# A change to a kernel

A Trainium2 kernel in raw Bass. Each change is traced through the code before it is run; then its result is given, and at the end why.

## The inputs

The reference program's inputs, by name, type and shape:

~~~text
x: float32 [4, 64, 128, 128]
L0_conv_w_embed: float32 [64, 128]
L0_conv_g1: float32 [128]
L0_conv_b1: float32 [128]
L0_conv_w_qkv: float32 [128, 384]
L0_conv_conv_w0: float32 [64, 1, 3, 3]
L0_conv_conv_b0: float32 [64]
L0_conv_conv_w1: float32 [64, 1, 3, 3]
L0_conv_conv_b1: float32 [64]
L0_conv_w_proj: float32 [128, 128]
L0_conv_b_proj: float32 [128]
L0_conv_g2: float32 [128]
L0_conv_b2: float32 [128]
L0_conv_w_fc1: float32 [128, 512]
L0_conv_b_fc1: float32 [512]
L0_conv_w_fc2: float32 [512, 128]
L0_conv_b_fc2: float32 [128]
L0_conv_w_out: float32 [128, 64]
L0_ffn_router_w: float32 [128, 8]
L0_ffn_router_b: float32 [8]
L0_ffn_expert_w: float32 [8, 128, 128]
L0_ffn_expert_b: float32 [8, 128]
~~~

## The kernel

This version passes the check below. Parts that the changes do not touch are left out, as marked.

~~~python
from contextlib import ExitStack
import concourse.bass as bass
from concourse import mybir
F32 = mybir.dt.float32
FP16 = mybir.dt.float16
ALU = mybir.AluOpType
ACT = mybir.ActivationFunctionType
AX = mybir.AxisListType
P = 128
B, C0, H, W = 4, 64, 128, 128
C = 2 * C0
NBR = 2
HB = C // 2
NH = 4
D = HB // NH
SS = 4
WT = H * SS
NW = H // SS
TOK = H * W
KC = WT // P
# ... lines 21 to 26 stand in the diff
MAXROW = 96
MAXUNIT = 1024.0
G8 = 8
STEPS = B * C0 // G8
DMA = 16
# ... lines 32 to 38 left out
        before = [b * NW + (self.w if self.branch == br else NW * self.branch) for br in range(NBR)]
# ... lines 40 to 43 left out
        return self._quads + (self._k - back) // 4 + 1
# ... lines 45 to 59 stand in the diff
            c = s + ahead
# ... lines 61 to 65 left out
        self.P, self.nP = stage(3)
        self.L, self.nL = stage(2)
        self.M, self.nM = stage(1)
# ... lines 69 to 83 left out
def build(nc, x, w_embed, g1, b1, w_qkv, conv_w0, conv_b0, conv_w1, conv_b1, w_proj, b_proj, g2, b2,
          w_fc1, b_fc1, w_fc2, b_fc2, w_out, router_w, router_b, expert_w, expert_b, out):
    xn_d = nc.dram_tensor("xn_scratch", (B * C0, H, W), F32).ap()
    x2_d = nc.dram_tensor("x2_scratch", (B * C0, H, W), F32).ap()
    conv0_d = nc.dram_tensor("conv0_scratch", (B, NW, HB, WT), F32).ap()
    conv1_d = nc.dram_tensor("conv1_scratch", (B, NW, 2, HB, WT // 2), F32).ap()
    x_rows = x.rearrange("b c h m -> (b c) h m")
    out_rows = out.rearrange("b c h m -> (b c) h m")
    with ExitStack() as ctx:
        def sb(name, shape, dt=F32):
            return ctx.enter_context(nc.sbuf_tensor(name, shape, dt))
        def sem(name):
            return ctx.enter_context(nc.semaphore(name))
        imgT = sb("imgT", [P, TOK])
        att0 = sb("att0", [P, TOK])
        work = sb("work", [P, 12288])
        vaug = sb("vaug", [P, 4, KC, NH, 32])
        parts = sb("parts", [P, 2, 2, WT], FP16)
        o_sb = sb("o_sb", [P, WT])
        vT = [sb("vT0", [P, 66, 6]), sb("vT1", [P, 6, 66])]
        v_own = sb("v_own", [P, 256])
        cv_acc = sb("cv_acc", [P, 256])
        cv_tmp = sb("cv_tmp", [P, 256])
        cv_out = sb("cv_out", [P, 256])
# ... lines 108 to 117 stand in the diff
        mx = sb("mx", [P, 2, 32])
        mxh = sb("mxh", [P, U], FP16)
        mxb = sb("mxb", [2 * U, P], FP16)
# ... lines 121 to 123 left out
        mv = sb("mv", [P, 2, 8, 2])
        lnr = sb("lnr", [P, 2, 4, 8])
        konst = sb("konst", [P, 6, 8])
        G1, B1, G2, B2, BP, BF2 = (cols[:, i:i + 1] for i in range(6))
        BF1 = [cols[:, 10 + i:11 + i] for i in range(NF)]
        EPS6, EPS5, NHALF, NEG1 = (konst[:, i, :] for i in range(4))
        RANK = konst[:, 5, :]
        workb = work[:, :].bitcast(FP16)
        qcat = workb[:, 0:8192].rearrange("p (q j n) -> p q j n", q=CATQ, j=NH)
        kcat = workb[:, 8192:16384].rearrange("p (q j n) -> p q j n", q=CATQ, j=NH)
# ... lines 134 to 148 stand in the diff
        d_xT = work[:, 5120:7168].rearrange("p (q t m) -> p q t m", q=2, t=G8)
        d_ew = work[:, 7168:8192].rearrange("p (e m) -> p e m", e=E)
        d_eb = work[0:E * G8, 8192:9216].rearrange("p (t m) -> p t m", t=G8)
        d_gT = work[0:E * G8, 9216:9344]
# ... lines 153 to 164 stand in the diff
        s_w, s_fc, d_w = sem("weights"), sem("mlp_weights"), sem("expert_weights")
        n_ld = [sem(f"n_load{i}") for i in range(2)]
        n_st = [sem(f"n_written{i}") for i in range(2)]
        a_ld = [sem(f"a_load{i}") for i in range(4)]
# ... lines 169 to 175 stand in the diff
        SP_OWNS = {DMA: n_st + s_cat + [s_mrow, s_cvd0, s_cvd1] + c_st + d_st}
        s_qk, s_vt, s_vk = sem("qk_made"), sem("vT_made"), sem("v_by_key_made")
        s_mxt, s_sm, s_st = sem("max_turned"), sem("max_scores"), sem("scores")
        s_pv, s_ot, s_bt = sem("values_summed"), sem("out_turned"), sem("recip_spread")
        a_e, a_tr = sem("a_embedded"), sem("a_turned")
        c_h, c_t1, c_t2 = sem("c_h"), sem("c_turned"), sem("c_turned_back")
        c_f1, c_f2, c_y = sem("c_fc1"), sem("c_fc2"), sem("c_y")
        d_tr, d_lg, d_gt = sem("d_turned"), sem("d_logits"), sem("d_gates_turned")
# ... lines 184 to 191 stand in the diff
        s_vte, s_vke, s_mxe = sem("vT_stored"), sem("v_by_key_stored"), sem("max_stored")
        s_oev = sem("out_stored")
# ... lines 194 to 201 stand in the diff
        s_rw = sem("recip_widened")
        n_bn, n_mv, a_bn, a_mv = sem("n_stats"), sem("n_moments"), sem("a_stats"), sem("a_moments")
        c_bn, c_mv, d_bn, d_mv = sem("c_stats"), sem("c_moments"), sem("d_stats"), sem("d_moments")
# ... lines 205 to 218 stand in the diff
            eng.sem_inc(s_settled, 1)
        def phase_end(eng, n):
            settle(eng)
# ... lines 222 to 228 stand in the diff
                    eng.sem_inc(s, start)
# ... lines 230 to 242 left out
        def by_column(ap):
            return ap.rearrange("p (y m c) -> p m y c", y=SS, m=NW)
        @block.sync
        def _(sp):
            start_up(sp, SP_OWNS)
# ... lines 248 to 255 stand in the diff
                load(wqk[:, br, HB:P], w_qkv[:, C + HB * br:C + HB * br + HB])
                for a in range(2):
                    load(wv[:, br, a, HB * a:HB * a + HB], w_qkv[:, 2 * C + HB * br:2 * C + HB * br + HB])
# ... lines 259 to 283 left out
            for q in range(2):
                sp.wait_ge(n_st[q], DMA * (STEPS // 2 + 1))
# ... lines 286 to 298 stand in the diff
                        sp.wait_ge(s_cv, t.nL + 2)
                        settle(sp)
# ... lines 301 to 331 left out
                settle(sp)
                phase_end(sp, b * 3 + 3)
# ... lines 334 to 358 stand in the diff
                phase_end(sp, b * 3 + 4)
            def d_load(s, q):
# ... lines 361 to 369 stand in the diff
            sp.wait_ge(d_set, 1)
            settle(sp)
            for t in range(G8):
                sp.dma_start(d_eb[E * t:E * t + E, t, :], expert_b).then_inc(d_w, DMA)
            sp.dma_start(d_rb, router_b.rearrange("(o e) -> o e", o=1).broadcast_to([P, E])) \
                .then_inc(d_w, DMA)
            for q in range(2):
# ... lines 377 to 384 stand in the diff
                sp.wait_ge(d_st[q], DMA * (STEPS // 2 + 1))
                settle(sp)
        @block.tensor
        def _(pe):
            start_up(pe, PE_OWNS)
            phase_end(pe, 1)
            pe.wait_ge(s_w, DMA * n_weights)
# ... lines 392 to 415 stand in the diff
                    j, i = k // KC, k % KC
                    if k == 0:
                        pe.wait_ge(s_cat[t.M.q], DMA * CAT_DMAS * t.M.fills(0) + DMA)
                    pe.wait_ge(s_red, U * t.nM + k + 1)
# ... lines 420 to 439 left out
                def slot(t):
# ... lines 441 to 489 left out
                    if t.P:
                        pe.wait_ge(s_vte, t.nP + 2)
                        pe.wait_ge(s_mxe, t.nM + (1 if t.M else 0) + 1)
                        pe.wait_ge(s_vke, t.nP + 1)
                        for i in range(2):
                            mm = pe.transpose(X2[:, P * i:P * i + P], v_own[:, P * i:P * i + P], ident[:, :])
                        mm.then_inc(s_vk, 1)
# ... lines 497 to 580 stand in the diff
            start_up(act, ACT_OWNS)
            act.wait_ge(s_w, DMA * n_weights)
            act.mul(wqk[:, :, 0:HB], wqk[:, :, 0:HB], float(D) ** -0.5).then_inc(s_qs, 1)
            def n_step(cur, nxt):
                if cur:
                    act.wait_ge(n_rs, cur.i + 3)
                    act.wait_ge(n_st[cur.k], DMA * cur.fill)
# ... lines 588 to 590 left out
                    a.then_inc(n_nm, 1)
            lookahead(act, STEPS, 2, n_step)
            phase_end(act, 1)
            with act.Fori(0, B) as b:
                def a_step(cur, nxt):
                    if cur:
# ... lines 597 to 603 stand in the diff
                        act.wait_ge(s_pv, KC * t.nT + u // NH + 15)
                    act.wait_ge(s_st, U * t.nT + u + 65)
                    act.activation(probs[:, u % 8, :], ST[u % 2], ACT.Exp).then_inc(s_exp, 1)
                def slot(t):
# ... lines 608 to 633 left out
                    if t.T:
                        act.wait_ge(s_pv, KC * t.nT + KC + 16)
                        act.wait_ge(s_att, t.nT + 1)
                        act.copy(o_sb[:, :], O).then_inc(s_oev, 1)
                    if t.P:
                        act.wait_ge(s_vk, t.nP + 2)
                        act.wait_ge(s_pv, KC * (t.nP - 3) + 16)
                        act.copy(vaug[:, t.P.q, :, :, 0:D],
                                 X2[:, 0:KC * HB].rearrange("p (c j d) -> p c j d", c=KC, j=NH)) \
# ... lines 643 to 669 stand in the diff
                    for t in range(G8):
# ... lines 671 to 685 stand in the diff
            lookahead(act, STEPS, 2, d_step)
# ... lines 687 to 696 stand in the diff
            for e in range(E):
                dve.memset(konst[:, 5, e:e + 1], float(E - e))
            dve.drain().then_inc(s_set, 1)
            def moments(tiles, k, stats_sem, moments_sem, n):
                for t, tile in enumerate(tiles):
                    a = dve.bn_stats(stat[:, k, t, :], tile)
                a.then_inc(stats_sem, 1)
                dve.wait_ge(stats_sem, n + 1)
                settle(dve)
                for t in range(len(tiles)):
                    a = dve.bn_aggr(mv[:, k, t, :], stat[:, k, t, :])
                a.then_inc(moments_sem, 1)
            def n_step(cur, nxt):
                if nxt:
                    dve.wait_ge(n_ld[nxt.k], DMA * nxt.fill)
                    dve.wait_ge(n_rs, nxt.i + 1)
# ... lines 713 to 715 left out
            with dve.Fori(0, B) as b:
# ... lines 717 to 731 stand in the diff
                phase_end(dve, b * 3 + 2)
# ... lines 733 to 739 left out
                def slot(t):
# ... lines 741 to 763 left out
                    if t.M:
# ... lines 765 to 768 left out
                        dve.tensor_scalar(mxh[:, :], m[:, 0:U], 1 / MAXUNIT, None, ALU.mult).then_inc(s_mh, 1)
                        dve.wait_ge(s_mh, t.nM + 1)
                        dve.scalar_tensor_tensor(out=m[:, U:2 * U], in0=mxh[:, :], scalar=-MAXUNIT, in1=m[:, 0:U],
                                                 op0=ALU.mult, op1=ALU.add).then_inc(s_mxs, 1)
                    if t.P:
                        dve.wait_ge(s_hb, t.nP + 1)
                        dve.tensor_tensor(parts[:, t.P.q % 2, 1, :], X0, parts[:, t.P.q % 2, 0, :], ALU.subtract) \
# ... lines 776 to 805 stand in the diff
            def spread(v):
                return v.unsqueeze(2).broadcast_to([P, G8, E])
# ... lines 808 to 810 left out
            def gating(j):
# ... lines 812 to 853 left out
                dve.wait_ge(d_gt, j.i + 1)
                dve.tensor_tensor(d_gate[:, j.k, :, :], oh1, oh2, ALU.add).then_inc(d_g, 1)
            def d_step(cur, nxt):
                if nxt:
                    dve.wait_ge(d_ld[nxt.k], DMA * nxt.fill)
# ... lines 859 to 884 stand in the diff
            lookahead(dve, STEPS, 2, d_step)
        @block.gpsimd
        def _(pool):
            start_up(pool, POOL_OWNS)
            pool.memset(ident[:, :], 0.0).then_inc(s_id, 1)
# ... lines 890 to 893 left out
            def ln_small(m, to, n, eps, step, steps_before, done):
                pool.tensor_tensor(to[:, 0, 0:n], m[:, 0:n, 1], eps[:, 0:n], ALU.add).then_inc(step, 1)
                pool.wait_ge(step, steps_before + 1)
                pool.tensor_tensor(to[:, 1, 0:n], to[:, 0, 0:n], NHALF[:, 0:n], ALU.pow).then_inc(step, 1)
                pool.wait_ge(step, steps_before + 2)
                pool.tensor_tensor(to[:, 2, 0:n], m[:, 0:n, 0], to[:, 1, 0:n], ALU.mult).then_inc(step, 1)
                pool.wait_ge(step, steps_before + 3)
                pool.tensor_tensor(to[:, 3, 0:n], to[:, 2, 0:n], NEG1[:, 0:n], ALU.mult).then_inc(done, 1)
            def n_step(cur, nxt):
                if nxt:
                    pool.wait_ge(n_mv, nxt.i + 1)
                    pool.wait_ge(n_nm, nxt.i + 1)
# ... lines 906 to 908 left out
            with pool.Fori(0, B) as b:
                def a_step(cur, nxt):
# ... lines 911 to 917 stand in the diff
                pool.memset(workb[PAIRS:MAXROW, 0:16384], 0.0)
# ... lines 919 to 921 left out
                def slot(t):
# ... lines 923 to 950 left out
                    else:
                        v = [z[:, :].rearrange("p (y m c) -> p y m c", y=SS, m=16) for z in (cv_acc, cv_tmp)]
                        ins = pool.tensor_tensor(cv_out[:, :].rearrange("p (m y c) -> p y m c", y=SS, m=16),
                                                 v[0], v[1], ALU.add)
# ... lines 955 to 973 stand in the diff
        "L0_conv_w_fc1", "L0_conv_b_fc1", "L0_conv_w_fc2", "L0_conv_b_fc2", "L0_conv_w_out", "L0_ffn_router_w",
# ... lines 975 to 989 left out
~~~

## The check

Each version is built for the chip and then run in the instruction-level simulator with its race detector on. The run must end, and the outputs must be finite and agree with the reference within bounds. A version can fail by a data race, a semaphore race, a deadlock, NaN or inf, wrong values, a read of memory that it has not written, or a refusal by the build. The simulator fills memory that was never written with NaN and refuses most reads of bytes that still belong to an earlier tile.

## Change 1, to the kernel above

~~~diff
--- before.py
+++ after.py
@@ -21,6 +21,7 @@
 FF = 4 * C
 NF = FF // P
 E = 8
+E_ACT = 4
 U = NH * KC
 CATQ = 4
 PAIRS = 4 * D
@@ -45,15 +46,18 @@
 class Step:
     def __init__(self, it, k, u):
         self.i, self.k, self.fill = u * it + k, k % u, it + k // u + 1
-def lookahead(eng, n, u, body):
-    body(None, Step(0, 0, u))
-    its = (n - 1) // u
+def stages(eng, n, u, depth, body):
+    def peeled(slots):
+        for s in slots:
+            body([Step(0, s + a, u) if 0 <= s + a < n else None for a in range(depth)])
+    its = (n - depth + 1) // u
+    peeled(range(1 - depth, 0))
     with eng.Fori(0, its) as it:
         for k in range(u):
-            body(Step(it, k, u), Step(it, k + 1, u))
-    for k in range(n - its * u):
-        last = k == n - its * u - 1
-        body(Step(its, k, u), None if last else Step(its, k + 1, u))
+            body([Step(it, k + a, u) for a in range(depth)])
+    peeled(range(its * u, n))
+def lookahead(eng, n, u, body):
+    stages(eng, n, u, 2, lambda steps: body(*steps))
 class Slot:
     def __init__(self, b, it, s, loop):
         def stage(ahead):
@@ -108,10 +112,10 @@
         wqk = sb("wqk", [P, NBR, P])
         wv = sb("wv", [P, NBR, 2, P])
         ident = sb("ident", [P, P])
-        wemb = sb("wemb", [C0, C])
+        wemb = sb("wemb", [P, 2, C])
         wpr = sb("wpr", [P, NBR, C])
         wprc = sb("wprc", [P, C])
-        wout = sb("wout", [P, C0])
+        wout = sb("wout", [P, P])
         cw = sb("cw", [P, NBR, 9])
         cb = sb("cb", [P, NBR])
         cols = sb("cols", [P, 10 + NF])
@@ -134,15 +138,15 @@
         probs = work[:, 8192:12288].rearrange("p (u n) -> p u n", u=8)
         rows_in = work[:, 0:2048].rearrange("p (q t m) -> p q t m", q=2, t=G8)
         rows_out = work[:, 2048:4096].rearrange("p (q t m) -> p q t m", q=2, t=G8)
-        xa = work[0:C0, 0:2048].rearrange("p (q n) -> p q n", q=4)
+        xa = work[:, 0:2048].rearrange("p (q n) -> p q n", q=4)
         ihat = work[:, 2048:3072].rearrange("p (q n) -> p q n", q=2)
-        cx = work[:, 0:3072].rearrange("p (t q n) -> p t q n", t=3, q=2)
-        cxo = work[0:C0, 3072:4096].rearrange("p (q n) -> p q n", q=2)
-        c_hT = work[:, 4096:5120].rearrange("p (q n) -> p q n", q=2)
-        c_nh, c_mT, c_hfin = work[:, 5120:5632], work[:, 5632:6144], work[:, 8192:8704]
-        c_g = work[:, 6144:8192].rearrange("p (f n) -> p f n", f=NF)
+        cx = work[:, 0:4096].rearrange("p (t q n) -> p t q n", t=2, q=4)
+        cxo = work[C0:P, 4096:5120].rearrange("p (q n) -> p q n", q=2)
+        c_hT = work[:, 5120:7168].rearrange("p (q n) -> p q n", q=4)
+        c_nh, c_mT, c_hfin = work[:, 7168:7680], work[:, 7680:8192], work[:, 8192:8704]
         fc1 = work[:, 8704:9216]
         fc2 = work[:, 9216:9728].rearrange("p (f n) -> p f n", f=NF)
+        c_g = work[:, 9728:11776].rearrange("p (f n) -> p f n", f=NF)
         d_x = work[:, 0:2048].rearrange("p (q t m) -> p q t m", q=2, t=G8)
         d_acc = work[:, 2048:4096].rearrange("p (q t m) -> p q t m", q=2, t=G8)
         d_xl = work[:, 4096:5120].rearrange("p (t m) -> p t m", t=G8)
@@ -153,12 +157,13 @@
         d_gate = work[:, 9344:9472].rearrange("p (q t e) -> p q t e", q=2, t=G8)
         d_t = work[:, 9472:9792].rearrange("p (i t e) -> p i t e", i=5, t=G8)
         d_s = work[:, 9792:9856].rearrange("p (i t) -> p i t", i=8)
+        d_scaled = imgT[:, 0:4096].rearrange("p (e u n) -> p e u n", e=8, u=4)
         d_rw, d_rb = work[:, 9856:9864], work[:, 9864:9872]
         ps = ctx.enter_context(nc.psum_tensor("ps", [P, 8, 512], F32))
         bank = [ps[:, i, :] for i in range(8)]
         SM, ST, O, X0, X1, X2 = bank[0:2], bank[2:4], bank[4], bank[5], bank[6], bank[7]
-        EA, TB = bank[0:2], bank[2:4]
-        CH, CT, CF, CM, CY = bank[0:2], bank[2], bank[3:5], bank[5], bank[6]
+        EA, TB = bank[0:4], bank[4:6]
+        CH, CT1, CT2, CF, CM, CY = bank[0], bank[1], bank[2], bank[3:5], bank[5], bank[6]
         DT, DL, DB, DY = bank[0:2], bank[2][:, 0:E * G8], bank[3], [ps[:, 4:6, :], ps[:, 6:8, :]]
         s_settled = sem("settled")
         s_phase = sem("phase")
@@ -169,7 +174,7 @@
         s_cat = [sem(f"cat_filled{i}") for i in range(CATQ)]
         s_mrow = sem("max_rows_filled")
         s_cvd0, s_cvd1 = sem("conv0_written"), sem("conv1_written")
-        c_ld = [sem(f"c_load{i}") for i in range(2)]
+        c_ld = [sem(f"c_load{i}") for i in range(4)]
         c_st = [sem(f"c_written{i}") for i in range(2)]
         d_ld = [sem(f"d_load{i}") for i in range(2)]
         d_st = [sem(f"d_written{i}") for i in range(2)]
@@ -184,8 +189,8 @@
         d_bm, d_y = sem("d_bias_made"), sem("d_experts")
         PE_OWNS = {1: [s_vk, s_bt, c_t2, c_f1, c_f2, c_y, d_tr, d_bm],
                    2: [s_mxt, a_tr, d_gt],
-                   4: [a_e],
-                   16: [s_pv, d_y],
+                   8: [a_e],
+                   16: [s_pv],
                    64: [s_st]}
         s_qs, s_exp = sem("q_scaled"), sem("exp_done")
         s_hb = sem("high_part")
@@ -194,8 +199,10 @@
         n_nm, a_ev = sem("n_normed"), sem("a_image")
         c_hs, c_gl, c_m = sem("c_h_stored"), sem("c_gelu"), sem("c_mlp_in")
         d_nm, d_xt, d_gte, d_e2 = sem("d_normed"), sem("d_xT"), sem("d_gT"), sem("d_exp")
-        ACT_OWNS = {1: [s_vte, s_vke, s_mxe, s_oev, c_m, d_xt, d_gte, d_e2],
-                    2: [s_exp, n_nm, a_ev, c_hs, c_gl, d_nm]}
+        d_sc = sem("d_experts_scaled")
+        ACT_OWNS = {1: [s_vte, s_vke, s_mxe, s_oev, d_xt, d_gte, d_e2],
+                    2: [s_exp, n_nm, a_ev, c_gl, d_nm],
+                    3: [d_sc]}
         s_dz, s_set, d_set = sem("zeros_set"), sem("constants_set"), sem("d_zeros_set")
         s_red, s_mh, s_mxs = sem("tile_max"), sem("max_high"), sem("max_split")
         s_lo, s_rec, s_att = sem("low_part"), sem("recip_done"), sem("att_stored")
@@ -205,14 +212,18 @@
         a_nm, c_nm, c_hf, c_xo = sem("a_normed"), sem("c_normed"), sem("c_sum"), sem("c_x_out")
         d_gs, d_df, d_g = sem("d_gate_step"), sem("d_logit_gap"), sem("d_gates")
         d_bi, d_ac, d_cb = sem("d_bias_added"), sem("d_expert_added"), sem("d_combined")
-        DVE_OWNS = {1: [s_lo, s_rec, s_att, c_xo, d_g, d_bi],
-                    2: [s_red, a_nm, c_nm, c_hf, d_cb]}
+        DVE_OWNS = {1: [s_lo, s_rec, s_att, c_m, c_hs, c_hf, c_xo, d_g, d_bi],
+                    2: [s_red, c_nm],
+                    4: [a_nm],
+                    3: [d_cb]}
         s_id, s_kset = sem("identity_set"), sem("fixed_rows_set")
         s_cv, s_cvc = sem("conv_done"), sem("conv_step")
         n_ln, n_rs, a_ln, a_rs = sem("n_ln_step"), sem("n_rstd"), sem("a_ln_step"), sem("a_rstd")
         c_ln, c_rs, d_ln, d_rs = sem("c_ln_step"), sem("c_rstd"), sem("d_ln_step"), sem("d_rstd")
+        d_sum, d_ps, d_out = sem("d_sum_step"), sem("d_partly_summed"), sem("d_summed")
         POOL_OWNS = {1: [s_cv],
-                     2: [n_rs, d_rs]}
+                     2: [n_rs, d_rs],
+                     3: [d_out]}
         block = ctx.enter_context(nc.Block())
         ENGINES = 5
         def settle(eng):
@@ -222,7 +233,7 @@
             eng.drain().then_inc(s_phase, 1)
             eng.wait_ge(s_phase, ENGINES * n)
             settle(eng)
-        n_weights = 37
+        n_weights = 38
         def start_up(eng, owns):
             for start, sems in owns.items():
                 for s in sems:
@@ -248,8 +259,9 @@
             def load(dst, src):
                 sp.dma_start(dst, src).then_inc(s_w, DMA)
             sp.wait_ge(s_set, 1)
-            load(wemb[:, :], w_embed)
-            load(wout[:, :], w_out)
+            for h in range(2):
+                load(wemb[C0 * h:C0 * h + C0, h, :], w_embed)
+            load(wout[:, C0:P], w_out)
             load(wprc[:, :], w_proj)
             for br in range(NBR):
                 load(wqk[:, br, 0:HB], w_qkv[:, HB * br:HB * br + HB])
@@ -286,13 +298,16 @@
                 settle(sp)
             phase_end(sp, 1)
             with sp.Fori(0, B) as b:
-                with sp.Fori(0, NW // 4) as it:
+                with sp.Fori(0, NW // 8) as it:
                     for q in range(4):
-                        i = it * 4 + q
-                        sp.wait_ge(a_e, b * NW + i + 1)
-                        settle(sp)
-                        sp.dma_start(xa[:, q, :], xn_d[bass.ds(b * C0, C0), bass.ds(i * SS, SS), :]
-                                     .rearrange("c y m -> c (y m)")).then_inc(a_ld[q], DMA)
+                        for h in range(2):
+                            i = it * 8 + 2 * q + h
+                            if h == 0:
+                                sp.wait_ge(a_e, b * NW + i + 2)
+                                settle(sp)
+                            sp.dma_start(xa[C0 * h:C0 * h + C0, q, :],
+                                         xn_d[bass.ds(b * C0, C0), bass.ds(i * SS, SS), :]
+                                         .rearrange("c y m -> c (y m)")).then_inc(a_ld[q], DMA)
                 phase_end(sp, b * 3 + 2)
                 def slot(t):
                     if t.L:
@@ -334,25 +349,25 @@
                 sp.dma_start(fc1, w_fc1).then_inc(s_fc, DMA)
                 sp.dma_start(fc2, w_fc2.rearrange("(f p) n -> p f n", p=P)).then_inc(s_fc, DMA)
                 def c_load(i, q):
-                    for t, src in enumerate((xn_d, x_rows)):
-                        sp.dma_start(cx[0:C0, t, q, :], src[bass.ds(b * C0, C0), bass.ds(i * SS, SS), :]
+                    for h, src in enumerate((xn_d, x_rows)):
+                        sp.dma_start(cx[C0 * h:C0 * h + C0, 0, q, :], src[bass.ds(b * C0, C0), bass.ds(i * SS, SS), :]
                                      .rearrange("c y m -> c (y m)")).then_inc(c_ld[q], DMA)
-                    sp.dma_start(cx[0:HB, 2, q, :], conv0_d[b, i]).then_inc(c_ld[q], DMA)
-                    sp.dma_start(cx[HB:P, 2, q, :].rearrange("p (a n) -> p a n", a=2),
+                    sp.dma_start(cx[0:HB, 1, q, :], conv0_d[b, i]).then_inc(c_ld[q], DMA)
+                    sp.dma_start(cx[HB:P, 1, q, :].rearrange("p (a n) -> p a n", a=2),
                                  conv1_d[b, i].rearrange("a c n -> c a n")).then_inc(c_ld[q], DMA)
                 def c_store(i, q):
                     sp.wait_ge(c_xo, b * NW + i + 2)
                     settle(sp)
                     sp.dma_start(x2_d[bass.ds(b * C0, C0), bass.ds(i * SS, SS), :].rearrange("c y m -> c (y m)"),
-                                 cxo[:, q, :]).then_inc(c_st[q], DMA)
-                for q in range(2):
+                                 cxo[:, q % 2, :]).then_inc(c_st[q % 2], DMA)
+                for q in range(4):
                     c_load(q, q)
-                with sp.Fori(0, NW // 2 - 1) as it:
-                    for q in range(2):
-                        c_store(it * 2 + q, q)
-                        c_load(it * 2 + q + 2, q)
-                for q in range(2):
-                    c_store(NW - 2 + q, q)
+                with sp.Fori(0, NW // 4 - 1) as it:
+                    for q in range(4):
+                        c_store(it * 4 + q, q)
+                        c_load(it * 4 + q + 4, q)
+                for q in range(4):
+                    c_store(NW - 4 + q, q)
                 for q in range(2):
                     sp.wait_ge(c_st[q], (b + 1) * (DMA * NW // 2) + DMA)
                     settle(sp)
@@ -361,9 +376,9 @@
                 sp.dma_start(d_x[:, q], x2_d[bass.ds(s * G8, G8)].rearrange("c h m -> h c m")) \
                     .then_inc(d_ld[q], DMA)
             def d_store(s, q):
-                sp.wait_ge(d_cb, G8 * (s + 1) + 2)
+                sp.wait_ge(d_out, G8 // 2 * (s + 1) + 3)
                 settle(sp)
-                sp.dma_start(out_rows[bass.ds(s * G8, G8)].rearrange("c h m -> h c m"), d_acc[:, q]) \
+                sp.dma_start(out_rows[bass.ds(s * G8, G8)].rearrange("c h w -> h c w"), d_acc[:, q]) \
                     .then_inc(d_st[q], DMA)
             sp.dma_start(d_rw, router_w).then_inc(d_w, DMA)
             sp.dma_start(d_ew, expert_w.rearrange("e d c -> d e c")).then_inc(d_w, DMA)
@@ -377,8 +392,10 @@
                 d_load(q, q)
             with sp.Fori(0, STEPS // 2 - 1) as it:
                 for q in range(2):
+                    sp.wait_ge(d_bi, 2 * (it * 2 + q) + 3)
+                    settle(sp)
+                    d_load(it * 2 + q + 2, q)
                     d_store(it * 2 + q, q)
-                    d_load(it * 2 + q + 2, q)
             for q in range(2):
                 d_store(STEPS - 2 + q, q)
             for q in range(2):
@@ -392,24 +409,25 @@
             pe.wait_ge(s_id, 2)
             pe.wait_ge(s_qs, 1)
             with pe.Fori(0, B) as b:
-                def a_step(cur, nxt):
-                    if nxt:
-                        n = b * NW + nxt.i
-                        pe.wait_ge(a_ld[nxt.k], DMA * (b * (NW // 4) + nxt.fill))
+                def a_step(steps):
+                    cur, _, new = steps
+                    if new:
+                        n = b * NW + new.i
+                        pe.wait_ge(a_ld[new.k // 2], 2 * DMA * (b * (NW // 8) + new.fill))
                         pe.wait_ge(a_nm, n + 1)
                         for t in range(4):
-                            mm = pe.matmul(EA[nxt.k % 2][:, P * t:P * t + P], xa[:, nxt.k, P * t:P * t + P],
-                                           wemb[:, :], start=True, stop=True)
+                            mm = pe.matmul(EA[new.k % 4][:, P * t:P * t + P], xa[:, new.k // 2, P * t:P * t + P],
+                                           wemb[:, new.k % 2, :], start=True, stop=True)
                         mm.then_inc(a_e, 1)
                     if cur:
                         n = b * NW + cur.i
-                        pe.wait_ge(a_nm, n + 3)
+                        pe.wait_ge(a_nm, n + 5)
                         pe.wait_ge(a_ev, n + 1)
                         for t in range(4):
                             mm = pe.transpose(TB[cur.k % 2][:, P * t:P * t + P],
                                               ihat[:, cur.k % 2, P * t:P * t + P], ident[:, :])
                         mm.then_inc(a_tr, 1)
-                lookahead(pe, NW, 4, a_step)
+                stages(pe, NW, 8, 3, a_step)
                 phase_end(pe, b * 3 + 2)
                 pe.wait_ge(s_kset, b + 1)
                 def scores_for_max(t, k):
@@ -497,84 +515,105 @@
                 pipeline(pe, b, slot)
                 phase_end(pe, b * 3 + 3)
                 pe.wait_ge(s_fc, (b + 1) * 2 * DMA)
-                def c_step(cur, nxt):
-                    if nxt:
-                        n = b * NW + nxt.i
-                        pe.wait_ge(c_ld[nxt.k], 4 * DMA * (b * (NW // 2) + nxt.fill))
-                        pe.wait_ge(c_hs, n + 1)
-                        terms = [(wemb[:, :], by_column(cx[0:C0, 0, nxt.k, :])),
-                                 (wpr[:, 0, :], att0[:, :].rearrange("p (m i x) -> p m i x", m=NW, i=NW)[:, :, nxt.i, :]),
-                                 (wpr[:, 1, :], by_column(imgT[:, bass.ds(nxt.i * WT, WT)])),
-                                 (wprc[:, :], cx[:, 2, nxt.k, :])]
-                        for m, (w, v) in enumerate(terms):
-                            mm = pe.matmul(CH[nxt.k], w, v, start=(m == 0), stop=(m == 3))
-                        mm.then_inc(c_h, 1)
-                    if cur:
-                        n = b * NW + cur.i
+                def c_step(steps):
+                    Y, M, N, A = steps
+                    if M:
+                        n = b * NW + M.i
                         pe.wait_ge(c_m, n + 2)
                         for f in range(NF):
                             pe.wait_ge(c_gl, NF * n + f + 1)
                             pe.matmul(CF[f % 2], fc1[:, P * f:P * f + P], c_mT, start=True, stop=True) \
                                 .then_inc(c_f1, 1)
-                    if nxt:
-                        n = b * NW + nxt.i
-                        pe.wait_ge(c_hs, n + 3)
+                    if Y:
+                        n = b * NW + Y.i
+                        pe.wait_ge(c_hf, n + 2)
+                        pe.wait_ge(c_xo, n + 1)
+                        pe.matmul(CY, wout[:, :], c_hfin, start=True, stop=True).then_inc(c_y, 1)
+                    if N:
+                        n = b * NW + N.i
+                        pe.wait_ge(c_nm, n + 3)
                         pe.wait_ge(c_m, n + 1)
                         for t in range(4):
-                            mm = pe.transpose(CT[:, P * t:P * t + P], c_hT[:, nxt.k, P * t:P * t + P], ident[:, :])
-                        mm.then_inc(c_t1, 1)
-                    if cur:
-                        n = b * NW + cur.i
-                        pe.wait_ge(c_hf, n + 2)
-                        for f in range(NF):
+                            mm = pe.transpose(CT2[:, P * t:P * t + P], c_nh[:, P * t:P * t + P], ident[:, :])
+                        mm.then_inc(c_t2, 1)
+                    if A:
+                        n = b * NW + A.i
+                        pe.wait_ge(c_ld[A.k], 4 * DMA * (b * (NW // 4) + A.fill))
+                        pe.wait_ge(c_hs, n + 1)
+                        terms = [(wemb[:, 0, :], by_column(cx[:, 0, A.k, :])),
+                                 (wpr[:, 0, :], att0[:, :].rearrange("p (m i x) -> p m i x", m=NW, i=NW)[:, :, A.i, :]),
+                                 (wpr[:, 1, :], by_column(imgT[:, bass.ds(A.i * WT, WT)])),
+                                 (wprc[:, :], cx[:, 1, A.k, :])]
+                        for m, (w, v) in enumerate(terms):
+                            mm = pe.matmul(CH, w, v, start=(m == 0), stop=(m == 3))
+                        mm.then_inc(c_h, 1)
+                    def second(fs):
+                        n = b * NW + M.i
+                        if fs[0] == 0:
+                            pe.wait_ge(c_hf, n + 1)
+                        for f in fs:
                             pe.wait_ge(c_gl, NF * n + f + 3)
                             mm = pe.matmul(CM, fc2[:, f, :], c_g[:, f, :], start=(f == 0), stop=(f == NF - 1))
-                        mm.then_inc(c_f2, 1)
-                    if nxt:
-                        pe.wait_ge(c_nm, b * NW + nxt.i + 3)
+                        if fs[-1] == NF - 1:
+                            mm.then_inc(c_f2, 1)
+                    if M:
+                        second([0, 1])
+                    if A:
+                        n = b * NW + A.i
+                        pe.wait_ge(c_hs, n + 2)
+                        pe.wait_ge(c_nm, n + 2)
                         for t in range(4):
-                            mm = pe.transpose(CT[:, P * t:P * t + P], c_nh[:, P * t:P * t + P], ident[:, :])
-                        mm.then_inc(c_t2, 1)
-                    if cur:
-                        n = b * NW + cur.i
-                        pe.wait_ge(c_hf, n + 3)
-                        pe.wait_ge(c_xo, n + 1)
-                        pe.matmul(CY[0:C0, :], wout[:, :], c_hfin, start=True, stop=True).then_inc(c_y, 1)
-                lookahead(pe, NW, 2, c_step)
+                            mm = pe.transpose(CT1[:, P * t:P * t + P], c_hT[:, A.k, P * t:P * t + P], ident[:, :])
+                        mm.then_inc(c_t1, 1)
+                    if M:
+                        second([2, 3])
+                stages(pe, NW, 4, 4, c_step)
                 phase_end(pe, b * 3 + 4)
             pe.wait_ge(d_w, DMA * (G8 + 3))
             def d_step(cur, nxt):
-                if nxt:
+                def turn():
                     pe.wait_ge(d_nm, nxt.i + 3)
                     pe.wait_ge(d_xt, 2 * nxt.i + 1)
                     for h in range(2):
                         for t in range(4):
                             mm = pe.transpose(DT[h][:, P * t:P * t + P], d_xl[:, 4 * h + t, :], ident[:, :])
                         mm.then_inc(d_tr, 1)
-                if nxt:
+                def logits():
                     pe.wait_ge(d_xt, 2 * nxt.i + 3)
                     pe.wait_ge(d_g, nxt.i + 1)
                     for t in range(G8):
                         mm = pe.matmul(DL[:, E * t:E * t + E], d_xT[:, nxt.k, t, :], d_rw, start=True, stop=True)
                     mm.then_inc(d_lg, 1)
+                def experts(ts):
+                    for t in ts:
+                        pe.wait_ge(d_cb, G8 * cur.i + t + 2)
+                        pe.wait_ge(d_sc, G8 * cur.i + t + 2)
+                        for h in range(2):
+                            mm = pe.matmul(DY[t % 2][:, h, :], d_xT[:, cur.k, t, :],
+                                           d_ew[:, 4 * h:4 * h + 4, :].rearrange("p e n -> p (e n)"),
+                                           start=True, stop=True)
+                        mm.then_inc(d_y, 1)
                 if cur:
                     pe.wait_ge(d_g, cur.i + 2)
                     pe.wait_ge(d_bi, 2 * cur.i + 1)
                     settle(pe)
                     pe.transpose(DB[0:E * G8, 0:P], d_gate[:, cur.k, :, :].rearrange("p t e -> p (t e)"),
                                  ident[:, :]).then_inc(d_gt, 1)
-                    for t in range(G8):
-                        if t < 2:
-                            pe.wait_ge(d_gte, cur.i + 2)
-                            pe.wait_ge(d_bi, 2 * cur.i + t + 1)
-                            pe.matmul(DB, d_gT, d_eb[:, 4 * t:4 * t + 4, :].rearrange("p t n -> p (t n)"),
-                                      start=True, stop=True).then_inc(d_bm, 1)
-                        pe.wait_ge(d_cb, G8 * cur.i + t + 1)
-                        for h in range(2):
-                            mm = pe.matmul(DY[t % 2][:, h, :], d_xT[:, cur.k, t, :],
-                                           d_ew[:, 4 * h:4 * h + 4, :].rearrange("p e n -> p (e n)"),
-                                           start=True, stop=True)
-                        mm.then_inc(d_y, 1)
+                    experts([0])
+                    for h in range(2):
+                        pe.wait_ge(d_gte, cur.i + 2)
+                        pe.wait_ge(d_bi, 2 * cur.i + h + 1)
+                        pe.matmul(DB, d_gT, d_eb[:, 4 * h:4 * h + 4, :].rearrange("p t n -> p (t n)"),
+                                  start=True, stop=True).then_inc(d_bm, 1)
+                        experts([1 + h])
+                if nxt:
+                    turn()
+                if cur:
+                    experts([3, 4, 5])
+                if nxt:
+                    logits()
+                if cur:
+                    experts([6, 7])
             lookahead(pe, STEPS, 2, d_step)
         @block.scalar
         def _(act):
@@ -597,7 +636,7 @@
                         act.wait_ge(a_tr, b * NW + cur.i + 3)
                         act.activation(imgT[:, bass.ds(cur.i * WT, WT)], TB[cur.k % 2], ACT.Identity,
                                        bias=B1, scale=G1).then_inc(a_ev, 1)
-                lookahead(act, NW, 4, a_step)
+                lookahead(act, NW, 8, a_step)
                 phase_end(act, b * 3 + 2)
                 def exponentials(t, u):
                     if u % NH == 0:
@@ -643,27 +682,31 @@
                             .then_inc(s_vke, 1)
                 pipeline(act, b, slot)
                 phase_end(act, b * 3 + 3)
-                def c_step(cur, nxt):
-                    if nxt:
-                        n = b * NW + nxt.i
-                        act.wait_ge(c_h, n + 1)
-                        act.wait_ge(c_hf, n + 1)
-                        act.activation(c_hT[:, nxt.k, :], CH[nxt.k], ACT.Identity, bias=BP, scale=1.0) \
-                            .then_inc(c_hs, 1)
-                    if cur:
-                        n = b * NW + cur.i
+                def c_step(steps):
+                    M = steps[1]
+                    if M:
+                        n = b * NW + M.i
                         act.wait_ge(c_f2, n + 1)
                         for f in range(NF):
                             act.wait_ge(c_f1, NF * n + f + 2)
                             act.activation(c_g[:, f, :], CF[f % 2], ACT.Gelu, bias=BF1[f]).then_inc(c_gl, 1)
-                    if nxt:
-                        n = b * NW + nxt.i
-                        act.wait_ge(c_t2, n + 2)
-                        act.wait_ge(c_f1, NF * n + 1)
-                        act.activation(c_mT, CT, ACT.Identity, bias=B2, scale=G2).then_inc(c_m, 1)
-                lookahead(act, NW, 2, c_step)
+                stages(act, NW, 4, 4, c_step)
                 phase_end(act, b * 3 + 4)
             def d_step(cur, nxt):
+                def scale(ts):
+                    for t in ts:
+                        act.wait_ge(d_y, G8 * cur.i + t + 1)
+                        act.wait_ge(d_out, G8 // 2 * cur.i + t // 2 + 2)
+                        for e in range(E_ACT):
+                            a = act.activation(d_scaled[:, e, t % 4, :],
+                                               DY[t % 2][:, e // 4, P * (e % 4):P * (e % 4) + P],
+                                               ACT.Copy, scale=d_gate[:, cur.k, t, e:e + 1])
+                        a.then_inc(d_sc, 1)
+                if cur:
+                    act.wait_ge(d_gt, cur.i + 3)
+                    act.wait_ge(d_bm, 2 * cur.i + 1)
+                    act.copy(d_gT, DB[0:E * G8, 0:P]).then_inc(d_gte, 1)
+                    scale([0, 1])
                 if nxt:
                     act.wait_ge(d_rs, nxt.i + 3)
                     act.wait_ge(d_tr, 2 * nxt.i + 1)
@@ -671,15 +714,15 @@
                         a = act.activation(d_xl[:, t, :], d_x[:, nxt.k, t, :], ACT.Identity,
                                            bias=lnr[:, nxt.k, 3, t:t + 1], scale=lnr[:, nxt.k, 1, t:t + 1])
                     a.then_inc(d_nm, 1)
+                if cur:
+                    scale([2, 3])
+                if nxt:
                     for h in range(2):
                         act.wait_ge(d_tr, 2 * nxt.i + h + 2)
-                        act.wait_ge(d_y, G8 * (nxt.i - 1) + 16)
                         act.copy(d_xT[:, nxt.k, 4 * h:4 * h + 4, :].rearrange("p t n -> p (t n)"), DT[h]) \
                             .then_inc(d_xt, 1)
                 if cur:
-                    act.wait_ge(d_gt, cur.i + 3)
-                    act.wait_ge(d_bm, 2 * cur.i + 1)
-                    act.copy(d_gT, DB[0:E * G8, 0:P]).then_inc(d_gte, 1)
+                    scale([4, 5, 6, 7])
                 if nxt:
                     act.wait_ge(d_df, nxt.i + 1)
                     act.activation(d_s[:, 1, :], d_s[:, 0, :], ACT.Exp).then_inc(d_e2, 1)
@@ -687,10 +730,10 @@
         @block.vector
         def _(dve):
             start_up(dve, DVE_OWNS)
-            for tile in (wpr, wv, vT[0], vT[1], vaug):
+            for tile in (wpr, wv, wemb, wout, vT[0], vT[1], vaug):
                 shape = tile.shape
                 dve.memset(tile[tuple(slice(None) for _ in shape)], 0.0).then_inc(s_dz, 1)
-            dve.wait_ge(s_dz, 5)
+            dve.wait_ge(s_dz, 7)
             dve.memset(vaug[:, :, :, :, D:D + 1], 1.0)
             for i, v in enumerate((1e-6, 1e-5, -0.5, -1.0, 0.0)):
                 dve.memset(konst[:, i, :], v)
@@ -717,15 +760,15 @@
                 def a_step(cur, nxt):
                     if nxt:
                         n = b * NW + nxt.i
-                        dve.wait_ge(a_e, n + 5)
-                        moments([EA[nxt.k % 2][:, P * t:P * t + P] for t in range(4)], nxt.k % 2, a_bn, a_mv, n)
+                        dve.wait_ge(a_e, n + 9)
+                        moments([EA[nxt.k % 4][:, P * t:P * t + P] for t in range(4)], nxt.k % 2, a_bn, a_mv, n)
                     if cur:
                         n = b * NW + cur.i
                         q = cur.k % 2
                         dve.wait_ge(a_rs, n + 1)
                         dve.wait_ge(a_tr, n + 1)
                         for t in range(4):
-                            a = dve.tensor_scalar(ihat[:, q, P * t:P * t + P], EA[q][:, P * t:P * t + P],
+                            a = dve.tensor_scalar(ihat[:, q, P * t:P * t + P], EA[cur.k % 4][:, P * t:P * t + P],
                                                   lnr[:, q, 1, t:t + 1], lnr[:, q, 3, t:t + 1], ALU.mult, ALU.add)
                         a.then_inc(a_nm, 1)
                 lookahead(dve, NW, 4, a_step)
@@ -776,30 +819,43 @@
                             .then_inc(s_lo, 1)
                 pipeline(dve, b, slot)
                 phase_end(dve, b * 3 + 3)
-                def c_step(cur, nxt):
-                    if nxt:
-                        n = b * NW + nxt.i
-                        dve.wait_ge(c_t1, n + 1)
-                        moments([CT[:, P * t:P * t + P] for t in range(4)], nxt.k, c_bn, c_mv, n)
+                def c_step(steps):
+                    Y, M, N, A = steps
+                    if N:
+                        n = b * NW + N.i
+                        q = N.k % 2
                         dve.wait_ge(c_rs, n + 1)
                         dve.wait_ge(c_t2, n + 1)
                         for t in range(4):
-                            a = dve.tensor_scalar(c_nh[:, P * t:P * t + P], CT[:, P * t:P * t + P],
-                                                  lnr[:, nxt.k, 1, t:t + 1], lnr[:, nxt.k, 3, t:t + 1],
+                            a = dve.tensor_scalar(c_nh[:, P * t:P * t + P], CT1[:, P * t:P * t + P],
+                                                  lnr[:, q, 1, t:t + 1], lnr[:, q, 3, t:t + 1],
                                                   ALU.mult, ALU.add)
                         a.then_inc(c_nm, 1)
-                    if cur:
-                        n = b * NW + cur.i
+                    if Y:
+                        n = b * NW + Y.i
+                        q = Y.k % 2
+                        dve.wait_ge(c_y, n + 2)
+                        dve.wait_ge(c_st[q], DMA * (b * (NW // 2) + 2 * Y.fill - 1 + Y.k // 2))
+                        dve.tensor_tensor(by_column(cxo[:, q, :]),
+                                          CY[C0:P, :].rearrange("p (m y c) -> p m y c", m=NW, y=SS),
+                                          by_column(cx[C0:P, 0, Y.k, :]), ALU.add).then_inc(c_xo, 1)
+                    if N:
+                        n = b * NW + N.i
+                        dve.wait_ge(c_t2, n + 2)
+                        dve.wait_ge(c_f1, NF * n + 1)
+                        dve.tensor_scalar(c_mT, CT2, G2, B2, ALU.mult, ALU.add).then_inc(c_m, 1)
+                    if A:
+                        n = b * NW + A.i
+                        dve.wait_ge(c_h, n + 1)
+                        dve.tensor_scalar(c_hT[:, A.k, :], CH, BP, None, ALU.add).then_inc(c_hs, 1)
+                        dve.wait_ge(c_t1, n + 1)
+                        moments([CT1[:, P * t:P * t + P] for t in range(4)], A.k % 2, c_bn, c_mv, n)
+                    if M:
+                        n = b * NW + M.i
                         dve.wait_ge(c_f2, n + 2)
-                        dve.wait_ge(c_y, n + 1)
-                        dve.scalar_tensor_tensor(out=c_hfin, in0=CM, scalar=BF2, in1=c_hT[:, cur.k, :],
+                        dve.scalar_tensor_tensor(out=c_hfin, in0=CM, scalar=BF2, in1=c_hT[:, M.k, :],
                                                  op0=ALU.add, op1=ALU.add).then_inc(c_hf, 1)
-                        dve.wait_ge(c_y, n + 2)
-                        dve.wait_ge(c_st[cur.k], DMA * (b * (NW // 2) + cur.fill))
-                        dve.tensor_tensor(by_column(cxo[:, cur.k, :]),
-                                          CY[0:C0, :].rearrange("p (m y c) -> p m y c", m=NW, y=SS),
-                                          by_column(cx[0:C0, 1, cur.k, :]), ALU.add).then_inc(c_xo, 1)
-                lookahead(dve, NW, 2, c_step)
+                stages(dve, NW, 4, 4, c_step)
                 phase_end(dve, b * 3 + 4)
             dve.memset(d_eb, 0.0).then_inc(d_set, 1)
             dve.wait_ge(d_w, DMA * (G8 + 3))
@@ -859,26 +915,31 @@
                     dve.wait_ge(d_rs, nxt.i + 1)
                     moments([d_x[:, nxt.k, t, :] for t in range(G8)], nxt.k, d_bn, d_mv, nxt.i)
                 if cur:
-                    dve.wait_ge(d_st[cur.k], DMA * cur.fill)
                     for t in range(G8):
-                        if t < 2:
-                            dve.wait_ge(d_bm, 2 * cur.i + t + 2)
-                            dve.tensor_tensor(d_acc[:, cur.k, 4 * t:4 * t + 4, :].rearrange("p t n -> p (t n)"), DB,
-                                              d_x[:, cur.k, 4 * t:4 * t + 4, :].rearrange("p t n -> p (t n)"),
+                        if t in (1, 2):
+                            h = t - 1
+                            dve.wait_ge(d_st[cur.k], DMA * cur.fill)
+                            dve.wait_ge(d_bm, 2 * cur.i + h + 2)
+                            dve.tensor_tensor(d_acc[:, cur.k, 4 * h:4 * h + 4, :].rearrange("p t n -> p (t n)"), DB,
+                                              d_x[:, cur.k, 4 * h:4 * h + 4, :].rearrange("p t n -> p (t n)"),
                                               ALU.add).then_inc(d_bi, 1)
-                        if t == 0 or t == 1:
-                            dve.wait_ge(d_bi, 2 * cur.i + t + 2)
-                        dve.wait_ge(d_y, G8 * cur.i + t + 17)
-                        acc = d_acc[:, cur.k, t, :]
-                        for e in range(E):
-                            ins = dve.scalar_tensor_tensor(
-                                out=acc, in0=DY[t % 2][:, e // 4, P * (e % 4):P * (e % 4) + P],
-                                scalar=d_gate[:, cur.k, t, e:e + 1], in1=acc, op0=ALU.mult, op1=ALU.add)
-                            if e < E - 1:
-                                ins.then_inc(d_ac, 1)
-                                dve.wait_ge(d_ac, (E - 1) * (G8 * cur.i + t) + e + 1)
-                            else:
-                                ins.then_inc(d_cb, 1)
+                        dve.wait_ge(d_y, G8 * cur.i + t + 1)
+                        dve.wait_ge(d_out, G8 // 2 * cur.i + t // 2 + 2)
+                        half = (E - E_ACT) // 2
+                        for m in range(half):
+                            for z in range(2):
+                                e = E_ACT + 2 * m + z
+                                y, g = DY[t % 2][:, e // 4, P * (e % 4):P * (e % 4) + P], d_gate[:, cur.k, t, e:e + 1]
+                                s = d_scaled[:, E_ACT + z, t % 4, :]
+                                if m == 0:
+                                    ins = dve.tensor_scalar(s, y, g, None, ALU.mult)
+                                else:
+                                    dve.wait_ge(d_ac, (half - 1) * 2 * (G8 * cur.i + t) + 2 * (m - 1) + z + 1)
+                                    ins = dve.scalar_tensor_tensor(out=s, in0=y, scalar=g, in1=s,
+                                                                   op0=ALU.mult, op1=ALU.add)
+                                if m < half - 1:
+                                    ins.then_inc(d_ac, 1)
+                        ins.then_inc(d_cb, 1)
                 if nxt:
                     dve.wait_ge(d_lg, nxt.i + 1)
                     gating(nxt)
@@ -911,7 +972,7 @@
                     if nxt:
                         n = b * NW + nxt.i
                         pool.wait_ge(a_mv, n + 1)
-                        pool.wait_ge(a_nm, n + 1)
+                        pool.wait_ge(a_nm, n + 3)
                         ln_small(mv[:, nxt.k % 2], lnr[:, nxt.k % 2], 4, EPS5, a_ln, 3 * n, a_rs)
                 lookahead(pool, NW, 4, a_step)
                 phase_end(pool, b * 3 + 2)
@@ -955,19 +1016,41 @@
                     ins.then_inc(s_cv, 1)
                 pipeline(pool, b, slot)
                 phase_end(pool, b * 3 + 3)
-                def c_step(cur, nxt):
-                    if nxt:
-                        n = b * NW + nxt.i
+                def c_step(steps):
+                    A = steps[3]
+                    if A:
+                        n = b * NW + A.i
                         pool.wait_ge(c_mv, n + 1)
                         pool.wait_ge(c_nm, n + 1)
-                        ln_small(mv[:, nxt.k], lnr[:, nxt.k], 4, EPS5, c_ln, 3 * n, c_rs)
-                lookahead(pool, NW, 2, c_step)
+                        ln_small(mv[:, A.k % 2], lnr[:, A.k % 2], 4, EPS5, c_ln, 3 * n, c_rs)
+                stages(pool, NW, 4, 4, c_step)
                 phase_end(pool, b * 3 + 4)
+            SUMS = E_ACT
             def d_step(cur, nxt):
+                def total(pairs):
+                    for h in pairs:
+                        n = G8 // 2 * cur.i + h
+                        pool.wait_ge(d_sc, G8 * cur.i + 2 * h + 5)
+                        pool.wait_ge(d_cb, G8 * cur.i + 2 * h + 5)
+                        pool.wait_ge(d_bi, 2 * cur.i + h // 2 + 2)
+                        v = [d_scaled[:, e, 2 * (h % 2):2 * (h % 2) + 2, :] for e in range(E_ACT + 2)]
+                        acc = d_acc[:, cur.k, 2 * h:2 * h + 2, :]
+                        pool.tensor_tensor(v[0], v[0], v[1], ALU.add).then_inc(d_sum, 1)
+                        pool.tensor_tensor(v[2], v[2], v[3], ALU.add).then_inc(d_sum, 1)
+                        pool.tensor_tensor(v[4], v[4], v[5], ALU.add).then_inc(d_sum, 1)
+                        pool.wait_ge(d_sum, SUMS * n + 2)
+                        pool.tensor_tensor(v[0], v[0], v[2], ALU.add).then_inc(d_sum, 1)
+                        pool.wait_ge(d_sum, SUMS * n + 3)
+                        pool.tensor_tensor(acc, acc, v[4], ALU.add).then_inc(d_ps, 1)
+                        pool.wait_ge(d_sum, SUMS * n + 4)
+                        pool.wait_ge(d_ps, n + 1)
+                        pool.tensor_tensor(acc, acc, v[0], ALU.add).then_inc(d_out, 1)
                 if nxt:
                     pool.wait_ge(d_mv, nxt.i + 1)
                     pool.wait_ge(d_nm, nxt.i + 1)
                     ln_small(mv[:, nxt.k], lnr[:, nxt.k], G8, EPS5, d_ln, 3 * nxt.i, d_rs)
+                if cur:
+                    total(range(G8 // 2))
             lookahead(pool, STEPS, 2, d_step)
 _INS = ["x", "L0_conv_w_embed", "L0_conv_g1", "L0_conv_b1", "L0_conv_w_qkv", "L0_conv_conv_w0", "L0_conv_conv_b0",
         "L0_conv_conv_w1", "L0_conv_conv_b1", "L0_conv_w_proj", "L0_conv_b_proj", "L0_conv_g2", "L0_conv_b2",
~~~

### Trace

1. The hunks in diff order:
- `E_ACT = 4`; `stages` with `depth`, and `lookahead` rebuilt on it.
- `wemb` [P,2,C] and `wout` [P,P].
- `work` views: `xa`, `cx` (t=2, q=4), `cxo` on partitions 64-127, `c_hT` q=4, `c_g` moved. `d_scaled` is placed in `imgT`.
- Banks: `EA` 0-3, `TB` 4-5, `CH` 0, `CT1` 1, `CT2` 2, with `CF`, `CM`, `CY` unchanged.
- Semaphores: `c_ld` x4, `a_e` starts at 8, `a_nm` 4, `d_y` 0, `d_cb`/`d_sc`/`d_out` 3. `c_m` and `c_hs` move to Vector at 1, `c_hf` to 1. New: `d_sum`, `d_ps`.
- SP: 38 weight loads, paired `xa` loads, 4-slot C loads, and the D load now ahead of the store.
- PE, ACT, DVE, Pool: A depth 3 on PE, C at four stages, D split over ACT, DVE and Pool.

2. `stages`. With depth 2, n=32, u=4: `peeled(range(-1,0))` gives [None, 0], `its`=31//4=7, loop s=0..27, peeled 28..31. A on PE: depth 3, u=8, its=30//8=3, s=0..23 with newest 25, then 24..31. C: its=29//4=7, s=0..27 with newest 30, then 28..31. `Step(0, s+a, u)` gives i=s+a and fill=k//u+1, the same as inside the loop. Every engine covers tiles 0..31.

3. Space. Growth is 512+256=768 B. The printed tensors sum: imgT+att0 131072, work 49152, vaug 8192, parts 4096, o_sb 2048, vT 3168, four 1 KiB conv tiles 4096, wqk 1024, wv 2048, ident 512, wemb 1024, wpr 1024, wprc 512, wout 512, cw+cb+cols 136, mx+mxh+mxb 544, mv+lnr+konst 576. That is 209736 of about 212,800. `stat` and anything else on lines 121-123 are left out, so the total cannot be closed; about 3,100 B remain for them.

4. Weights. Does anything read unwritten bytes of `wemb` or `wout`? DVE memsets seven tiles, `wait_ge(s_dz, 7)`, then drains into `s_set`, which SP awaits before `load`. The loads write `wemb[0:64,0]`, `wemb[64:128,1]` and `wout[:,64:128]`; the zeros elsewhere cancel the other half. The count rises by one, 37 to 38.

5. Phase A loads. Tile i uses slot (i//2)%4. Before tiles 8,9, SP waits `a_e >= 10`, which is 8+2, tiles 0 and 1 done. PE waits `a_ld[k//2] >= 32*(4b+fill)`, both DMAs of the pair, so all 128 partitions hold finite data.

6. Phase A banks. PE's new tile n waits `a_nm >= n+1` = 4+(n-4)+1, so EA[n%4] was normalised. Its cur waits `a_nm >= n+5`. DVE waits `a_e >= n+9`. Pool waits `a_nm >= n+3`, tile n-2, so `lnr[n%2]` is free. `mv[n%2]` is rewritten for n+2 only after DVE's norm of n waited `a_rs >= n+1`. TB reuse waits `a_ev >= n+1`, start 2. PE's newest 4 at s=2 needs norm 0, which needs only `a_e` for tiles 0 and 1. No cycle.

7. Phase C layout: cx 0-4096, cxo 4096-5120, c_hT 5120-7168, c_nh 7168-7680, c_mT 7680-8192, c_hfin to 8704, fc1 to 9216, fc2 to 9728, c_g to 11776 of 12288. Disjoint.

8. Phase C counts, slot s: Y=s, M=s+1, N=s+2, A=s+3.
- CH: `c_hs >= n+1` (start 1) means n-1 was read.
- CT1: `c_nm >= n+2` (start 2) means n-1 was normed.
- CT2: `c_m >= n+1`. CM: `c_hf >= n+1`. CY: `c_xo >= n+1`.
- c_mT: `c_f1 >= 4n+1` means fc1 of n-1 is complete. c_nh: `c_t2 >= n+1`.
- CF: `c_gl >= 4n+f+1`, gelu two back. c_g: `c_f2 >= n+1`.

9. DVE's old `c_y >= n+1` before `c_hfin` is gone. Can M(s+1) overwrite c_hfin while PE reads it for Y(s)? In the same slot DVE runs Y first, with `dve.wait_ge(c_y, n + 2)` for tile s, and that line covers it.

10. `cxo` reuse: tile i follows 16b+i//2 stores on q; the wait 16*(16b+2*fill-1+k//2) with start 16 equals exactly that. Tile 5: fill 2, k 1 gives 48=16+32. The cx slot is reloaded only after `c_store` waits `c_xo` for the same tile; PE's read precedes that transitively. CY[64:128], cx[64:128] and cxo share partitions, and only one input is in PSUM.

11. Phase C progress. DVE in slot s: norm N (from last slot's CT1), Y needs PE Y, mT needs PE N and fc1 of M, hT needs PE CH, moments need the CT1 transposes, hf needs `c_f2`. PE order is fc1 M, Y, N, CH, second[0,1], CT1, second[2,3]. PE's first waits (c_m of s+1, c_hf of s) were met in DVE's slot s-1. Each later wait on DVE is met by an earlier DVE item. It runs through s=-3 (A0 only) too.

12. Phase D on PE. Tile j=8i+t waits `d_cb` and `d_sc >= j+2` = 3+(j-2)+1, so both readers left DY[t%2]. ACT reads e 0-3, which is banks 4 or 6; DVE reads e 4-7, banks 5 or 7. The Trainium skill's PSUM page makes any two engines in one bank and quadrant a collision, reads included; here the banks differ. DB: `d_bi >= 2i+h+1` means the last bias was read; `d_gte >= i+2` precedes the bias matmul that overwrites the turned gates.

13. Removed ACT wait on `d_y` before writing `d_xT[nxt.k]`: could step nxt-2 still be read? ACT has already run `scale([2, 3])`, which waited d_y >= 8*cur+4, beyond all experts of nxt-2. For nxt=0,1 the slot is fresh.

14. `d_gate[nxt.k]` is now read by ACT as scale. DVE's gating(nxt) follows d_y of tile 7 of cur; PE issued that only after `d_sc` for tile 5 of cur, so all of nxt-2 was scaled.

15. `d_scaled`, slot t%4. Writers wait `d_out >= p+2` with p=4i+t//2, start 3: pair p-2 summed. Pool pair h waits d_sc and d_cb at 8i+2h+5 = 3+8i+2h+2, and d_bi at 2i+h//2+2. Of eight e planes, 0-5 are written and read. DVE: `d_ac` gains 2 per tile, waits 2j+z+1. Pool: `d_sum` gains 4 per pair, waits 4n+2, 4n+3, 4n+4, then `d_ps` n+1. Each core takes Pool instructions in order, so completions keep order. All Pool operands are SBUF.

16. SP in D. Load s+2 waits d_bi >= 2s+3, both biases of step s; moments and normalising of s precede those through gates. Store s waits d_out >= 4(s+1)+3. DVE waits d_st >= 16*fill before the bias.

17. Phase D progress. ACT: gT, scale 0-1, xl, scale 2-3, xT, scale 4-7. PE: gates, 0, bias, 1, bias, 2, turn, 3-5, logits, 6-7. turn needs xl; 3 follows turn; xT needs turn; 5 needs scale 3; logits need xT; 6 needs scale 4. Scale 4 needs pair 0, which Pool sums after ln of nxt, whose moments DVE issued at slot start. No cycle.

18. Operand legality: ACT Copy with a [P,1] fp32 scale from SBUF and a PSUM input. The ScalarE pages of the Trainium skill allow pointer scale and name special operand handling for Copy without detail, a small residue.

19. Weighing: no wait count is off and no reuse is uncovered. The riskiest new access is the split read of DY with `d_scaled` reuse, closed by the paired `d_cb`/`d_sc` waits and by `d_out >= p+2`. Residual risks are the space sum and Copy's operand. The forecast is a pass.

Verdict before the run: it passes the check (chance of passing: 84 in 100).

### Result

The version passed the check.

## Why change 1 passed

A near version failed with a data race:

~~~text
PsumBankConflict: PSUM bank conflict (core 0): Activation READ(ps) and the earlier PE WRITE(ps) both use PSUM bank 4, partitions 0-31, and nothing orders them: the earlier instruction is PE instruction #19602 and engine Activation is only synchronized with PE instructions through #19601.
Prior Instruction I-5263 :  PE Matmult wait:S[d_experts_scaled]>=R[PE_tmp_5259] out=[dt.float32@ps_set+2048:[[4096, 128], [1, 512]]] in=[dt.float32@work_set+7168:[[12288, 128], [1, 512]], dt.float32@work_set+5120:[[12288, 128], [1, 128]]] start_tensor_calc=True stop_tensor_calc=True tile_size=(128, 128) tile_position=(0, 0) 
[cut]
~~~

From that version to this one:

~~~diff
--- before.py
+++ after.py
@@ -191,5 +191,5 @@
                    2: [s_mxt, a_tr, d_gt],
                    8: [a_e],
-                   16: [s_pv, d_y],
+                   16: [s_pv],
                    64: [s_st]}
         s_qs, s_exp = sem("q_scaled"), sem("exp_done")
~~~

The version holds, and the easiest place to break it was the new read of `DY` by ACT and DVE in phase D. Both wait `d_y >= G8 * cur.i + t + 1`. With `PE_OWNS` giving `16: [s_pv]`, `d_y` starts at 0. Tile j = 8i+t makes it j+1 when its second matmul finishes, so the wait means tile j is in PSUM. The kernel before change 1 started `d_y` at 16, and its DVE waited `G8 * cur.i + t + 17`, the same margin.

The near version differs only in `16: [s_pv, d_y]`. There the first sixteen waits (j+1 from 1 to 16) are met by the start value alone, without any expert matmul. Its message names an ACT read of bank 4 and PE #19602. That instruction takes `work` at 7168 and 5120, which are `d_ew` half 0 and `d_xT` slot 0, t 0, so it is `experts([0])` of an even step, likely the first. ACT was synchronised through #19601, likely the gate transpose behind `act.wait_ge(d_gt, cur.i + 3)`.

The deciding rule comes from the code: where nothing else orders the pair, a wait count must be at least the start value plus the increments needed. The bank conflict comes from the message, and the Trainium skill's PSUM page states the same hazard.

The trace in hindsight. The forecast was right. Step 12 treats the reuse of `DY` (j+2 = 3+(j-2)+1) and the separate banks for ACT and DVE, both correctly, but never writes out the fill side: `d_y` start 0 against j+1. Step 1 notes "`d_y` 0". Step 13 uses "waited d_y >= 8*cur+4", which with a start of 16 would not prove all experts of nxt-2 complete, and step 19 credits the reuse waits alone. The deciding count was therefore only implicit. Step 3 recounts to 209736 bytes, leaving about 3,100, and rested on left-out lines; the pass settles that it fits. The pass also settles step 18's doubt about Copy with a pointer scale for the build and simulator, not for the chip. Step 15's in-order completion on Pool is an inference.

To carry over. When a change adds a reader of a semaphore or alters its start value, recompute start plus increments for every fill-side wait as well as every reuse wait. Try the first trip, where a start that is too high lets the consumer run before the producer.
